# A change to a kernel

A Trainium2 kernel in raw Bass. Each change is traced through the code before it is run; then its result is given, and at the end why.

## The inputs

The reference program's inputs, by name, type and shape:

~~~text
L0_attn_x: float32 [4, 1024, 128]
L0_attn_conv_w: float32 [128, 1, 4]
L0_attn_conv_b: float32 [128]
L0_attn_x_proj_dt_w: float32 [64, 128]
L0_attn_dt_proj_w: float32 [128, 64]
L0_attn_dt_proj_b: float32 [128]
L0_attn_B_proj_w: float32 [16, 128]
L0_attn_C_proj_w: float32 [16, 128]
L0_attn_A_log: float32 [128, 16]
L0_attn_D_param: float32 [128]
L0_ffn_gate_w: float32 [8, 128]
L0_ffn_gate_b: float32 [8]
L0_ffn_w1: float32 [8, 128, 176]
L0_ffn_b1: float32 [8, 176]
L0_ffn_w3: float32 [8, 128, 176]
L0_ffn_b3: float32 [8, 176]
L0_ffn_w2: float32 [8, 176, 128]
L0_ffn_b2: float32 [8, 128]
L0_ffn_sw1: float32 [128, 176]
L0_ffn_sb1: float32 [176]
L0_ffn_sw3: float32 [128, 176]
L0_ffn_sb3: float32 [176]
L0_ffn_sw2: float32 [176, 128]
L0_ffn_sb2: float32 [128]
L0_c: float32 [4, 128]
L0_wmod: float32 [128, 768]
~~~

## The kernel

This version passes the check below. Parts that the changes do not touch are left out, as marked.

~~~python
from contextlib import ExitStack
import concourse.bass as bass
from concourse import mybir
ALU = mybir.AluOpType
ACT = mybir.ActivationFunctionType
AX = mybir.AxisListType
F32 = mybir.dt.float32
BF16 = mybir.dt.bfloat16
U32 = mybir.dt.uint32
F32R = mybir.dt.float32r
HIGH_BITS = 0xFFFFF000
P = 128
CH = 512
SUB = CH // P
NB = 4
L = 1024
NCH = NB * L // CH
NS = 16
TAPS = 4
R = 64
E = 8
H = 176
HR = E * H
HA = HR + H
JR = HR // P
JA = -(-HA // P)
# ... lines 27 to 29 left out
HP = 3
assert HR % P == 0
def width(j):
    return P if j < JA - 1 else LAST
class Chunk:
    def __init__(self, off, i=None, mult=0):
        self.off, self.i, self.mult = off, i, mult
        self.par = off % 2
    def plus(self, d):
        return Chunk(self.off + d, self.i, self.mult)
# ... lines 40 to 49 stand in the diff
        if mix and slot <= JR:
            out.append(("R", slot - 1))
        if scan and slot in SLOT_STATES:
            out.append(("N", SLOT_STATES[slot]))
    if scan:
        out += [("N", n) for n in range(LATE, NS)]
# ... lines 56 to 58 left out
def adaln_kernel(nc, x, conv_w, conv_b, xdt_w, dt_w, dt_b, b_w, c_w, a_log, d_par, gate_w, gate_b,
# ... lines 60 to 63 left out
    with ExitStack() as ctx:
        def sb(name, shape, dt=F32):
            return ctx.enter_context(nc.sbuf_tensor(name, shape, dt))
        def bank(name, dt=F32):
# ... lines 68 to 76 left out
        vec = sb("vec", [P, 32])
        B1, B3, CONVB, DPAR, DTB, SB2 = 0, JA, 2 * JA, 2 * JA + 1, 2 * JA + 2, 2 * JA + 3
# ... lines 79 to 88 left out
        convw_sb = sb("convw_sb", [P, TAPS])
# ... lines 90 to 93 left out
        b2_rows = sb("b2_rows", [3 * E, P])
        b2_rest = sb("b2_rest", [3 * E, P])
        b2_part = sb("b2_part", [3 * E, 3, P], BF16)
# ... lines 97 to 106 stand in the diff
        iota_f = sb("iota_f", [P, E])
        x_sb = sb("x_sb", [P, 2, SUB, P])
        stats = sb("stats", [P, 2, SUB, 6])
# ... lines 110 to 116 left out
        h_t = sb("h_t", [P, 2, TAPS - 1 + CH])
        cv = sb("cv", [P, 2, CH])
        xc = sb("xc", [P, 2, CH])
# ... lines 120 to 125 left out
        dt_sb = sb("dt_sb", [P, CH])
        u_sb = sb("u_sb", [P, 2, CH])
        b_split = sb("b_split", [96, 2, CH], BF16)
        b_rest = sb("b_rest", [96, CH])
        c_rows = sb("c_rows", [32, CH])
        c_all = sb("c_all", [P, NS, CH])
        decay = sb("decay", [P, NS, CH])
        wmod_sb = decay[:, 14:16, :].rearrange("p n t -> p (n t)")[:, 0:6 * P]
        sel_part = decay[0:3 * E, 8:13, :].rearrange("p n t -> p (n t)").bitcast(BF16)[:, 0:3 * JR * P]\
            .rearrange("p (g f) -> p g f", g=3)
        h_s = sb("h_s", [P, HRING, CH])
# ... lines 137 to 153 stand in the diff
        nmax = sb("nmax", [P, SUB])
        ls = sb("ls", [P, SUB, E])
        ge = sb("ge", [P, SUB, E])
# ... lines 157 to 167 left out
        rw_t = sb("rw_t", [3 * E, CH], BF16)
# ... lines 169 to 171 left out
        p1_bank = bank("p1_bank")
        y_bank = bank("y_bank")
        misc = bank("misc")
# ... lines 175 to 202 stand in the diff
        def alone(eng):
            eng.nop(nofuse=True)
        def run(eng, step):
            step(0, Chunk(0), True, False, True)
            with eng.Fori(0, (NCH - 2) // 2) as i:
                step(1, Chunk(1, i, 2), True, True, True)
                step(2, Chunk(2, i, 2), True, True, True)
            step(NCH - 1, Chunk(NCH - 1), True, True, False)
            step(NCH, Chunk(NCH), False, True, False)
        @block.sync
        def _(sp):
            def rows(dst, src, s):
                sp.dma_start(dst, src).then_inc(s, 16)
# ... lines 216 to 218 left out
            sp.wait_ge(vz, 1)
# ... lines 220 to 224 left out
            rows(vec_rows[B3 + JR + 1:B3 + JA, 0:LAST], one(sb3)[:, P:H], wr_in)
            rows(vec_rows[CONVB:CONVB + 1, :], one(conv_b), wr_in)
            rows(vec_rows[DPAR:DPAR + 1, :], one(d_par), wr_in)
            rows(vec_rows[DTB:DTB + 1, :], one(dt_b), wr_in)
            rows(vec_rows[SB2:SB2 + 1, :], one(sb2), wr_in)
            rows(w1_all[:, 0:HR].rearrange("p (e h) -> p e h", e=E), w1.rearrange("e d h -> d e h"), w_in)
            rows(w1_all[:, HR:HA], sw1, w_in)
            rows(w3_all[:, 0:HR].rearrange("p (e h) -> p e h", e=E), w3.rearrange("e d h -> d e h"), w_in)
            rows(w3_all[:, HR:HA], sw3, w_in)
            rows(w2_sb[:, 0:JR, :], w2.rearrange("e h d -> (e h) d").rearrange("(k p) d -> p k d", p=P), w2_in)
            rows(w2_sb[:, JR, :], sw2[0:P, :], w2_in)
# ... lines 236 to 242 stand in the diff
            def save_c(k):
                sp.wait_ge(crow_ready, k.count(1, 1))
                sp.dma_start(c_dram[k.par], c_rows[NS:2 * NS, :]).then_inc(c_dram_in, 16)
                sp.wait_ge(c_dram_in, k.count(16, 16))
                alone(sp)
            def spread_c(k, g):
                if k.i is not None or k.off:
                    sp.wait_ge(cmul, k.count(NS, 4 * g + 4 - NS))
                src = c_dram[k.par, 4 * g:4 * g + 4, :].rearrange("(a n) t -> a n t", a=1)
                sp.dma_start(c_all[:, 4 * g:4 * g + 4, :], src.broadcast_to([P, 4, CH])).then_inc(c_in[g], 16)
            def store(k):
                sp.wait_ge(out_ready, k.count(1, 1))
                alone(sp)
                num = k.off if k.i is None else k.i * k.mult + k.off
                sp.dma_start(out_tok[num], o_sb[:, k.par, :].rearrange("p (s d) -> p s d", s=SUB))\
                  .then_inc(st_out, 16)
                sp.wait_ge(st_out, k.count(16, 16))
                alone(sp)
# ... lines 261 to 263 left out
            def step(number, c, scan, mix, prep):
                if prep:
                    load_x(c.plus(1))
                    save_c(c.plus(1))
                    for g in range(3):
                        spread_c(c.plus(1), g)
                if mix:
                    store(c.plus(-1))
                if prep:
                    spread_c(c.plus(1), 3)
            run(sp, step)
        @block.gpsimd
        def _(pool):
# ... lines 277 to 284 stand in the diff
                               pattern=[[-1, P]], channel_multiplier=1).then_inc(idb_set, 1)
            for g in range(3):
# ... lines 287 to 299 left out
            pool.tensor_tensor(flat, sel_part[:, 0, :], sel_part[:, 1, :], ALU.add).then_inc(sel_e, 1)
            pool.wait_ge(sel_e, 1)
            pool.tensor_tensor(flat, flat, sel_part[:, 2, :], ALU.add).then_inc(sel_e, 1)
            pool.memset(half[:, :], -0.5).then_inc(half_set, 1)
# ... lines 304 to 319 left out
            def add(k, n):
# ... lines 321 to 345 left out
        def _(act):
# ... lines 347 to 357 left out
            for g in range(3):
                act.dma_start(b2_rows[E * g:E * g + E, :], b2).then_inc(wm_in, 16)
# ... lines 360 to 365 stand in the diff
                act.activation(h_t[:, k.par, TAPS - 1:], misc[:, :], ACT.Identity, bias=mod_prep[:, 0:1],
                               scale=mod_prep[:, 1:2]).then_inc(ht_ready, 1)
            def conv_silu(k):
                act.wait_ge(conv_ready, k.count(1, 1))
                act.activation(xc[:, k.par, :], cv[:, 1, :], ACT.Silu, bias=vec[:, CONVB:CONVB + 1])\
                   .then_inc(xc_ready, 1)
            def softplus_ends(k):
                bias = vec[:, DTB:DTB + 1]
                act.wait_ge(zdt_ready, k.count(1, 1))
                act.activation(z_abs[:, :], misc[:, :], ACT.Abs, bias=bias).then_inc(zdt_abs, 1)
                act.activation(z_pos[:, :], misc[:, :], ACT.Relu, bias=bias).then_inc(zdt_used, 1)
            def softplus(k):
                act.wait_ge(zdt_abs, k.count(1, 1))
                act.activation(e_neg[:, :], z_abs[:, :], ACT.Exp, scale=-1.0).then_inc(eneg_ready, 1)
                act.wait_ge(eneg_ready, k.count(1, 1))
                act.activation(e_one[:, :], e_neg[:, :], ACT.Identity, bias=1.0).then_inc(eone_ready, 1)
                act.wait_ge(eone_ready, k.count(1, 1))
                act.activation(l_one[:, :], e_one[:, :], ACT.Ln).then_inc(lone_ready, 1)
            def split_high(k):
                act.wait_ge(bcp_ready, k.count(1, 1))
                act.activation(b_split[:, k.par, :], misc[0:96, :], ACT.Copy).then_inc(bhi_ready, 1)
                act.activation(c_rows[:, :], misc[0:32, :], ACT.Copy).then_inc(crow_ready, 1)
# ... lines 388 to 391 left out
            def decays(k, first, end):
                if first == 0:
                    act.wait_ge(dt_ready, k.count(1, 1))
                    if k.i is None and k.off == 0:
                        act.wait_ge(mod_ps, 1)
                        act.wait_ge(sel_e, 2)
                for n in range(first, end):
                    if k.i is not None or k.off:
                        act.wait_ge(scan_done, k.count(NS, n + 1 - NS))
                    act.activation(decay[:, n, :], dt_sb[:, :], ACT.Exp, scale=a_neg[:, n:n + 1])\
                       .then_inc(decay_ready, 1)
            def u3_tile(k, j):
                m = width(j)
                act.wait_ge(p3_ready, k.count(JA, j + 1))
                if j >= 2:
                    act.wait_ge(z_done, k.count(JA, j - 1))
                act.activation(u3[0:m, j % 2, :], p3_bank[0:m, :], ACT.Identity, bias=vec[0:m, B3 + j:B3 + j + 1])\
                   .then_inc(u3_done, 1)
            def silu_tile(k, j):
                m = width(j)
                act.wait_ge(z_done, k.count(JA, j + 1))
                if j < JR:
                    dst = s_sb[0:m, j % 2, :]
                    if j >= 2:
                        act.wait_ge(hg_done, k.count(JR, j - 1))
                else:
                    dst = hg[0:m, j % HP, :]
# ... lines 419 to 424 stand in the diff
            split_high(Chunk(0))
            split_mid(Chunk(0))
            softplus(Chunk(0))
# ... lines 428 to 444 stand in the diff
                    act.wait_ge(ls_ready, g.count(1, 1))
# ... lines 446 to 451 stand in the diff
                    silu_tile(g, 0)
                    act.wait_ge(rwT_ready, g.count(1, 1))
                    act.activation(rw_t[:, :], misc[0:3 * E, :], ACT.Copy).then_inc(rwt_ready, 1)
                    for slot in range(2, JA + 1):
                        if slot < JA:
# ... lines 457 to 471 stand in the diff
                    conv_silu(p)
# ... lines 473 to 484 stand in the diff
            pe.wait_ge(id_set, 1)
            pe.wait_ge(wm_in, 16 * 13)
            pe.transpose(misc[:, 0:2 * NS + E], proj_rows[:, :], ident[0:2 * NS + E, 0:2 * NS + E])\
              .then_inc(projT, 1)
            pe.transpose(p3_bank[0:R, 0:P], dt_rows[:, :], ident[:, :]).then_inc(dtT, 1)
            pe.wait_ge(cond_ready, 1)
            pe.transpose(in_bank[0][:, 0:NB], cond_act[:, :], ident[0:NB, 0:NB]).then_inc(condT, 1)
            pe.wait_ge(wr_in, 16 * 10)
            pe.transpose(bc_bank[0][:, 0:32], vec_rows[:, :], ident[0:32, 0:32]).then_inc(vecT, 1)
            pe.wait_ge(dtt_ready, 1)
            pe.matmul(y_bank[:, 0:P], xdt_sb[:, :], dt_t[:, :], start=True, stop=True).then_inc(stepw_ps, 1)
            pe.wait_ge(condt_ready, 1)
            for j in range(6):
                mm = pe.matmul(p1_bank[:, NB * j:NB * j + NB], wmod_sb[:, j * P:(j + 1) * P], cond_t[:, :],
                               start=True, stop=True)
            mm.then_inc(mod_ps, 1)
            pe.wait_ge(vec_ready, 1)
            pe.wait_ge(proj_ready, 1)
            pe.wait_ge(mod_ready, 1)
            pe.wait_ge(bcw_ready, 1)
            pe.wait_ge(stepw_ready, 1)
            def tok_to_feat(src):
# ... lines 507 to 516 stand in the diff
                pe.matmul(misc[:, :], step_w[:, :], xc[:, k.par, :], start=True, stop=True).then_inc(zdt_ready, 1)
            def bc_proj(k):
                pe.wait_ge(zdt_used, k.count(1, 1))
                pe.wait_ge(zdt_abs, k.count(1, 1))
                pe.matmul(misc[0:96, :], bc_w[:, :, :].rearrange("p a n -> p (a n)"), xc[:, k.par, :],
                          start=True, stop=True).then_inc(bcp_ready, 1)
            pe.wait_ge(xn1, 1)
            tok_to_feat(xn[:, 0, :, :]).then_inc(xnT1, 1)
# ... lines 525 to 527 left out
            def step(number, c, scan, mix, prep):
# ... lines 529 to 531 left out
                def ring(kind, n):
                    q = order.index((kind, n))
                    if q >= 2:
                        kind0, n0 = order[q - 2]
                        if kind0 == "N":
                            pe.wait_ge(ub_done, c.count(NS, n0 + 1))
# ... lines 538 to 553 left out
                def experts_in(j):
# ... lines 555 to 559 left out
                    for hi, lo, to, done in ((w3_hi, w3_lo, p3_bank, p3_ready), (w1_hi, w1_lo, p1_bank, p1_ready)):
                        if j and done is p1_ready:
                            pe.wait_ge(z_done, g.count(JA, j))
# ... lines 563 to 566 left out
                def experts_out(j):
                    m = width(j)
                    if j < JR:
                        pe.wait_ge(hg_done, g.count(JR, j + 1))
                    else:
                        pe.wait_ge(s_done, g.count(JA, j + 1))
                    pe.matmul(y_bank[:, :], w2_sb[0:m, j, :], hg[0:m, j % HP, :], start=(j == 0),
                              stop=(j == JA - 1)).then_inc(w2_done, 1)
                def prep_transpose():
                    pe.wait_ge(xn1, p.count(1, 1))
                    if mix:
                        pe.wait_ge(rwt_ready, g.count(1, 1))
                    else:
                        pe.wait_ge(brest_ready, p.count(1, 0))
                        pe.wait_ge(crow_ready, p.count(1, 0))
                    tok_to_feat(xn[:, 0, :, :]).then_inc(xnT1, 1)
# ... lines 583 to 590 stand in the diff
                    pe.wait_ge(xn2, g.count(1, 1))
                    pe.wait_ge(x2_done, g.count(1, 1))
                    tok_to_feat(xn[:, 1, :, :]).then_inc(xnT2, 1)
                    pe.wait_ge(h2_ready, g.count(1, 1))
                    for s in range(SUB):
                        mm = pe.matmul(misc[:, s * E:(s + 1) * E], h2_t[:, s * P:(s + 1) * P],
                                       proj_t[:, 2 * NS:2 * NS + E], start=True, stop=True)
                    mm.then_inc(lg_ready, 1)
                for n in range(4, EARLY):
                    state(n)
                if mix:
                    if number == 1:
                        pe.wait_ge(wsplit_ready, 2)
                        pe.wait_ge(w2_in, 16 * 3)
                        pe.wait_ge(sel_e, 2)
                        pe.wait_ge(b2_ready, 1)
# ... lines 607 to 609 left out
                    for s in range(SUB):
                        mm = pe.matmul(misc[0:3 * E, s * P:(s + 1) * P],
                                       rw_part[:, s, :, :].rearrange("p a e -> p (a e)"), ident_b[:, :],
                                       start=True, stop=True)
                    mm.then_inc(rwT_ready, 1)
                    for slot in range(1, JA + 2):
# ... lines 616 to 621 left out
                        if slot in SLOT_STATES:
                            state(SLOT_STATES[slot])
                        if slot == 1 and prep:
                            prep_transpose()
                        if slot >= 2:
                            experts_out(slot - 2)
# ... lines 628 to 636 stand in the diff
                        prep_transpose()
                    for slot in sorted(SLOT_STATES):
                        state(SLOT_STATES[slot])
                        if slot == 9:
                            step_sizes(p)
                        if slot == 10:
                            bc_proj(p)
# ... lines 644 to 654 stand in the diff
            dve.memset(vec_rows[:, :], 0.0).then_inc(vz, 1)
            dve.memset(h_t[:, 0, 0:TAPS - 1], 0.0).then_inc(halo_set, 1)
            dve.wait_ge(projT, 1)
            dve.tensor_copy(proj_t[:, :], misc[:, 0:2 * NS + E]).then_inc(proj_ready, 1)
# ... lines 659 to 661 left out
            dve.tensor_copy(cond_t[:, :], in_bank[0][:, 0:NB]).then_inc(condt_ready, 1)
            dve.wait_ge(vecT, 1)
            dve.tensor_copy(vec[:, :], bc_bank[0][:, 0:32]).then_inc(vec_ready, 1)
# ... lines 665 to 669 left out
            dve.tensor_copy(step_w[:, :], y_bank[:, 0:P]).then_inc(stepw_ready, 1)
            dve.wait_ge(aexp_ready, 1)
            dve.tensor_scalar(a_neg[:, :], a_exp[:, :], -1.0, None, ALU.mult).then_inc(aneg_ready, 1)
            dve.wait_ge(mod_ps, 1)
            dve.tensor_copy(mod[:, :, :].rearrange("p j b -> p (j b)"), p1_bank[:, 0:6 * NB]).then_inc(mod_ready, 1)
            dve.wait_ge(mod_ready, 1)
            for a, j in enumerate((2, 5)):
                dve.tensor_scalar(sign[:, a, :], mod[:, j, :], 0.0, 2.0, ALU.is_ge, ALU.mult).then_inc(mod_a, 1)
                dve.wait_ge(mod_a, 3 * a + 1)
                dve.scalar_tensor_tensor(size[:, a, :], sign[:, a, :], -1.0, mod[:, j, :], ALU.add, ALU.mult)\
                   .then_inc(mod_a, 1)
                dve.wait_ge(mod_a, 3 * a + 2)
                dve.tensor_scalar(size[:, a, :], size[:, a, :], 0.25, None, ALU.max).then_inc(mod_a, 1)
            dve.wait_ge(mod_a, 6)
# ... lines 684 to 698 stand in the diff
            dve.wait_ge(b2_a, 1)
            dve.tensor_tensor(b2_rest[:, :], b2_rows[:, :], b2_part[:, 0, :], ALU.subtract).then_inc(b2_b, 1)
            dve.wait_ge(b2_b, 1)
            dve.tensor_copy(b2_part[:, 1, :], b2_rest[:, :]).then_inc(b2_c, 1)
            dve.wait_ge(b2_c, 1)
            dve.tensor_tensor(b2_part[:, 2, :], b2_rest[:, :], b2_part[:, 1, :], ALU.subtract).then_inc(b2_ready, 1)
            dve.wait_ge(iota_set, 1)
            def moments(k, which, src, s_stats, s_mv, s_ve):
                for s in range(SUB):
                    st = dve.bn_stats(stats[:, which, s, :], src[:, s, :])
                st.then_inc(s_stats, 1)
                dve.wait_ge(s_stats, k.count(1, 1))
                alone(dve)
                for s in range(SUB):
                    ag = dve.bn_aggr(mv[:, which, s, :], stats[:, which, s, :])
                ag.then_inc(s_mv, 1)
                dve.wait_ge(s_mv, k.count(1, 1))
                dve.tensor_scalar(ve[:, which, :], mv[:, which, :, 1], EPS, None, ALU.add).then_inc(s_ve, 1)
            def normalise(k, which, src, s_r, s_nt, s_rstd, s_xn):
                dve.wait_ge(s_r, k.count(1, 1))
                t = nt[:, which, :, :]
                dve.tensor_tensor(t[:, 0, :], r0[:, which, :], r0[:, which, :], ALU.mult).then_inc(s_nt, 1)
                dve.wait_ge(s_nt, k.count(2, 1))
                dve.scalar_tensor_tensor(t[:, 1, :], t[:, 0, :], -0.5, ve[:, which, :], ALU.mult, ALU.mult)\
                   .then_inc(s_nt, 1)
                dve.wait_ge(s_nt, k.count(2, 2))
                dve.scalar_tensor_tensor(rstd[:, which, :], t[:, 1, :], 1.5, r0[:, which, :], ALU.add, ALU.mult)\
                   .then_inc(s_rstd, 1)
                dve.wait_ge(s_rstd, k.count(1, 1))
                for s in range(SUB):
                    ts = dve.tensor_scalar(xn[:, which, s, :], src[:, s, :], mv[:, which, s, 0:1],
                                           rstd[:, which, s:s + 1], ALU.subtract, ALU.mult)
                ts.then_inc(s_xn, 1)
# ... lines 732 to 736 left out
            def convolve(k, t):
                h = h_t[:, k.par, :]
                if t == 0:
                    dve.wait_ge(ht_ready, k.count(1, 1))
                    if k.par == 1:
                        dve.tensor_copy(h[:, 0:TAPS - 1], h_t[:, 0, CH:CH + TAPS - 1]).then_inc(halo, 1)
                        dve.wait_ge(halo, (k.off // 2 + 1) if k.i is None else k.i + k.off // 2 + 1)
                    dve.tensor_scalar(cv[:, 0, :], h[:, 0:CH], convw_sb[:, 0:1], None, ALU.mult)\
                       .then_inc(conv_step, 1)
                else:
                    dve.wait_ge(conv_step, k.count(3, t))
                    dve.scalar_tensor_tensor(cv[:, t % 2, :], h[:, t:t + CH], convw_sb[:, t:t + 1],
                                             cv[:, (t - 1) % 2, :], ALU.mult, ALU.add)\
                       .then_inc(conv_step if t < TAPS - 1 else conv_ready, 1)
            def step_miss(k):
                dve.wait_ge(eone_ready, k.count(1, 1))
                dve.scalar_tensor_tensor(miss[:, :], e_one[:, :], 1.0, e_neg[:, :], ALU.subtract, ALU.subtract)\
                   .then_inc(miss_ready, 1)
            def step_base(k):
                dve.wait_ge(miss_ready, k.count(1, 1))
                dve.tensor_tensor(z_pos[:, :], z_pos[:, :], miss[:, :], ALU.subtract).then_inc(base_ready, 1)
            def step_size(k):
                dve.wait_ge(lone_ready, k.count(1, 1))
# ... lines 760 to 765 stand in the diff
                dve.wait_ge(dt_ready, k.count(1, 1))
                dve.tensor_tensor(u_sb[:, k.par, :], dt_sb[:, :], xc[:, k.par, :], ALU.mult).then_inc(u_ready, 1)
            def b_remainder(k):
                dve.wait_ge(bhi_ready, k.count(1, 1))
                dve.wait_ge(crow_ready, k.count(1, 1))
                dve.tensor_tensor(b_rest[:, :], misc[0:96, :], b_split[:, k.par, :], ALU.subtract)\
                   .then_inc(brest_ready, 1)
            def b_low(k):
                dve.wait_ge(bmid_ready, k.count(2, 2))
                low = b_split[64:96, k.par, :]
# ... lines 776 to 786 left out
            def step(number, c, scan, mix, prep):
# ... lines 788 to 804 left out
                def state_input(n):
# ... lines 806 to 809 left out
                    dve.wait_ge(bb_ready, c.count(NS, n + 1))
                    if n >= 2 or number:
                        dve.wait_ge(scan_done, c.count(NS, n - 1))
                    dve.tensor_tensor(in_bank[n % 2][:, :], u_sb[:, c.par, :], spread("N", n)[:, :], ALU.mult)\
                       .then_inc(ub_done, 1)
                def hidden(j):
                    m = width(j)
                    dve.wait_ge(u3_done, g.count(JA, j + 1))
                    dve.wait_ge(p1_ready, g.count(JA, j + 1))
                    if j >= 2:
                        dve.wait_ge(s_done, g.count(JA, j - 1))
                    dve.scalar_tensor_tensor(z_sb[0:m, j % 2, :], p1_bank[0:m, :],
                                             vec[0:m, B1 + j:B1 + j + 1], u3[0:m, j % 2, :],
                                             ALU.add, ALU.mult).then_inc(z_done, 1)
                def weigh(j):
                    dve.wait_ge(s_done, g.count(JA, j + 1))
                    dve.wait_ge(rwb_ready, g.count(JR, j + 1))
                    if j >= HP:
                        dve.wait_ge(w2_done, g.count(JA, j - HP + 1))
                    dve.tensor_tensor(hg[:, j % HP, :], s_sb[:, j % 2, :], spread("R", j)[:, :],
# ... lines 830 to 863 stand in the diff
                    state_input(n)
                if mix:
                    dve.wait_ge(h2_ready, g.count(1, 1))
                    dve.tensor_scalar(h2_m.bitcast(U32), h2_t[:, :].bitcast(U32), HIGH_BITS, None,
                                      ALU.bitwise_and).then_inc(hh_ready, 1)
                    logits = misc[:, 0:SUB * E].rearrange("p (s e) -> p s e", s=SUB)
                    dve.wait_ge(lg_ready, g.count(1, 1))
                    dve.tensor_reduce(nmax[:, :], logits, AX.X, ALU.max, negate=True).then_inc(nmax_ready, 1)
                    dve.wait_ge(hh_ready, g.count(1, 1))
                    dve.tensor_copy(h2_hi[:, :], h2_m)
                    dve.tensor_tensor(h2_lo[:, :], h2_t[:, :], h2_m, ALU.subtract)\
                       .then_inc(h2s_ready, 1)
                    dve.wait_ge(nmax_ready, g.count(1, 1))
                    dve.tensor_tensor(ls[:, :, :], logits, nmax[:, :].unsqueeze(2).broadcast_to([P, SUB, E]),
                                      ALU.add).then_inc(ls_ready, 1)
# ... lines 879 to 928 left out
                if number == 0:
                    dve.wait_ge(w_in, 16 * 4)
                    for part, whole in ((w1_m, w1_all), (w3_m, w3_all)):
                        dve.tensor_scalar(part.bitcast(U32), whole.bitcast(U32), HIGH_BITS, None,
                                          ALU.bitwise_and).then_inc(whi_ready, 1)
                    for q, (hi, lo, part, whole) in enumerate(((w1_hi, w1_lo, w1_m, w1_all),
                                                               (w3_hi, w3_lo, w3_m, w3_all))):
                        dve.wait_ge(whi_ready, q + 1)
                        dve.tensor_copy(hi[:, :], part)
                        dve.tensor_tensor(lo[:, :], whole, part, ALU.subtract).then_inc(wsplit_ready, 1)
                pending = None
                for slot in range(1, JA + 1):
                    if mix and slot < JA:
                        hidden(slot)
                    if pending is not None:
                        scan_state(pending)
                        pending = None
                    if mix and slot <= JR:
                        weigh(slot - 1)
                    if scan and slot in SLOT_STATES:
# ... lines 949 to 978 stand in the diff
        'L0_ffn_gate_w', 'L0_ffn_gate_b', 'L0_ffn_w1', 'L0_ffn_b1', 'L0_ffn_w3', 'L0_ffn_b3', 'L0_ffn_w2',
        'L0_ffn_b2', 'L0_ffn_sw1', 'L0_ffn_sb1', 'L0_ffn_sw3', 'L0_ffn_sb3', 'L0_ffn_sw2', 'L0_ffn_sb2',
# ... lines 981 to 1000 left out
~~~

## The check

Each version is built for the chip and then run in the instruction-level simulator with its race detector on. The run must end, and the outputs must be finite and agree with the reference within bounds. A version can fail by a data race, a semaphore race, a deadlock, NaN or inf, wrong values, a read of memory that it has not written, or a refusal by the build. The simulator fills memory that was never written with NaN and refuses most reads of bytes that still belong to an earlier tile.

## Change 1, to the kernel above

~~~diff
--- before.py
+++ after.py
@@ -40,10 +40,11 @@
     def count(self, per, extra):
         v = self.off * per + extra
         return v if self.i is None else self.i * (self.mult * per) + v
-EARLY = 5
-SLOT_STATES = {1: 5, 3: 6, 4: 7, 6: 8, 7: 9, 9: 10, 10: 11, 12: 12, 13: 13}
+EARLY = 6
+SLOT_STATES = {1: 6, 2: 7, 4: 8, 6: 9, 8: 10, 9: 11, 10: 12, 11: 13, 12: 14, 13: 15}
 LATE = EARLY + len(SLOT_STATES)
-DECAYS_1, DECAYS_2, DECAYS_3 = 2, 9, 13
+DECAYS_0, DECAYS_1, DECAYS_2, DECAYS_3 = 4, 4, 10, 14
+AT_HT, AT_CONV, AT_SILU, AT_ENDS, AT_SPLIT, AT_MID, AT_SOFT = 2, 2, 6, 8, 8, 9, 9
 def ring_order(scan, mix):
     out = [("N", n) for n in range(EARLY)] if scan else []
     for slot in range(1, JA + 1):
@@ -97,10 +98,14 @@
         mod = sb("mod", [P, 6, NB])
         sign = sb("sign", [P, 2, NB])
         size = sb("size", [P, 2, NB])
-        mods = sb("mods", [P, NB, 7])
+        mods = sb("mods", [P, NB, 8])
         mod_prep = sb("mod_prep", [P, 2])
-        mod_mix = sb("mod_mix", [P, 5])
+        mod_mix = sb("mod_mix", [P, 4])
+        mod_gate = sb("mod_gate", [P, 2])
+        gate_diag = sb("gate_diag", [P, 2, P])
+        probe = sb("probe", [P, 1])
         ident = sb("ident", [P, P])
+        zeros = sb("zeros", [1, CH], BF16)
         ident_b = sb("ident_b", [P, P], BF16)
         sel_state = sb("sel_state", [3 * 32, NS, P], BF16)
         sel_expert = sb("sel_expert", [3 * E, JR, P], BF16)
@@ -137,17 +142,16 @@
         hc = sb("hc", [P, 2, CH])
         carry = sb("carry", [P, NS])
         acc = sb("acc", [P, 2, CH])
-        mix_work = sb("mix_work", [P, 12 + HP, CH])
+        mix_work = sb("mix_work", [P, 11 + HP, CH])
         x2, o_sb = mix_work[:, 0:2, :], mix_work[:, 2:4, :]
-        y_d, v2 = mix_work[:, 4, :], mix_work[:, 5, :]
-        u3, z_sb, s_sb = mix_work[:, 6:8, :], mix_work[:, 8:10, :], mix_work[:, 10:12, :]
-        hg = mix_work[:, 12:, :]
-        v_t = y_d
+        v2 = mix_work[:, 4, :]
+        u3, z_sb, s_sb = mix_work[:, 5:7, :], mix_work[:, 7:9, :], mix_work[:, 9:11, :]
+        hg = mix_work[:, 11:, :]
         h2_m = v2
         w_flat = mix_work[:, :, :].rearrange("p n t -> p (n t)")
         w1_all, w3_all = w_flat[:, 0:HA], w_flat[:, HA:2 * HA]
         w1_m, w3_m = w_flat[:, 2 * HA:3 * HA], w_flat[:, 3 * HA:4 * HA]
-        assert 4 * HA <= (12 + HP) * CH
+        assert 4 * HA <= (11 + HP) * CH
         h2_t = sb("h2_t", [P, CH])
         h2_hi = sb("h2_hi", [P, CH], F32R)
         h2_lo = sb("h2_lo", [P, CH], F32R)
@@ -175,28 +179,28 @@
         misc_t = misc[:, :].rearrange("p (s d) -> p s d", s=SUB)
         names = """w_in wr_in w2_in wm_in vz x_in ones_set id_set idb_set selz sel_s selp sel_e iota_set halo_set
         vecT vec_ready projT proj_ready bcw_ready cond_ready condT condt_ready dtT dtt_ready stepw_ps stepw_ready
-        mod_ps mod_ready mod_a mod_b mods_ready aexp_ready aneg_ready b2_a b2_b b2_c b2_ready modp_set modm_set
+        mod_ps mod_ready mod_a mod_b mods_ready aexp_ready aneg_ready b2_a b2_b b2_c b2_ready modp_set modm_set modg_set
         st1 mv1 ve1 r1 nt1 rstd1 xn1 xnT1 ht_ready halo conv_step conv_ready xc_ready zdt_ready zdt_abs zdt_used
         eneg_ready eone_ready lone_ready lzero_ready miss_ready dt_ready u_ready bcp_ready bhi_ready crow_ready
         brest_ready bmid_ready b_ready c_dram_in decay_ready
         bb_ready ub_done scan_done carry_done cmul acc_step acc_ready
-        w_ready v_ready vT_ready x2_done st2 mv2 ve2 r2 nt2 rstd2 xn2 xnT2 h2_ready hh_ready h2s_ready whi_ready wsplit_ready half_set base_ready lg_ready nmax_ready ls_ready
+        x2_ready x2_done diag_set mods_b st2 mv2 ve2 r2 nt2 rstd2 xn2 xnT2 h2_ready hh_ready h2s_ready whi_ready wsplit_ready half_set base_ready lg_ready nmax_ready ls_ready
         ge_ready gsum_ready grec_ready score_ready biased_ready top_ready topi_ready topf_ready hot_ready hots_ready
         rw_ready rwh_ready rwr_ready rwm_ready r3_ready rwT_ready rwt_ready
-        p3_ready u3_done p1_ready z_done s_done rwb_ready hg_done w2_done v2_ready v2T_ready out_ready
+        p3_ready u3_done p1_ready z_done s_done rwb_ready hg_done w2_done v2_ready out_ps out_ready
         st_out"""
         S = {n: sem(n) for n in names.split()}
         (w_in, wr_in, w2_in, wm_in, vz, x_in, ones_set, id_set, idb_set, selz, sel_s, selp, sel_e, iota_set,
          halo_set, vecT, vec_ready, projT, proj_ready, bcw_ready, cond_ready, condT, condt_ready, dtT, dtt_ready,
          stepw_ps, stepw_ready, mod_ps, mod_ready, mod_a, mod_b, mods_ready, aexp_ready, aneg_ready, b2_a, b2_b,
-         b2_c, b2_ready, modp_set, modm_set, st1, mv1, ve1, r1, nt1, rstd1, xn1, xnT1, ht_ready, halo, conv_step,
+         b2_c, b2_ready, modp_set, modm_set, modg_set, st1, mv1, ve1, r1, nt1, rstd1, xn1, xnT1, ht_ready, halo, conv_step,
          conv_ready, xc_ready, zdt_ready, zdt_abs, zdt_used, eneg_ready, eone_ready, lone_ready, lzero_ready, miss_ready,
          dt_ready, u_ready, bcp_ready, bhi_ready, crow_ready, brest_ready, bmid_ready, b_ready,
-         c_dram_in, decay_ready, bb_ready, ub_done, scan_done, carry_done, cmul, acc_step, acc_ready, w_ready,
-         v_ready, vT_ready, x2_done, st2, mv2, ve2, r2, nt2, rstd2, xn2, xnT2, h2_ready, hh_ready, h2s_ready, whi_ready, wsplit_ready, half_set, base_ready, lg_ready, nmax_ready,
+         c_dram_in, decay_ready, bb_ready, ub_done, scan_done, carry_done, cmul, acc_step, acc_ready,
+         x2_ready, x2_done, diag_set, mods_b, st2, mv2, ve2, r2, nt2, rstd2, xn2, xnT2, h2_ready, hh_ready, h2s_ready, whi_ready, wsplit_ready, half_set, base_ready, lg_ready, nmax_ready,
          ls_ready, ge_ready, gsum_ready, grec_ready, score_ready, biased_ready, top_ready, topi_ready, topf_ready,
          hot_ready, hots_ready, rw_ready, rwh_ready, rwr_ready, rwm_ready, r3_ready, rwT_ready, rwt_ready,
-         p3_ready, u3_done, p1_ready, z_done, s_done, rwb_ready, hg_done, w2_done, v2_ready, v2T_ready,
+         p3_ready, u3_done, p1_ready, z_done, s_done, rwb_ready, hg_done, w2_done, v2_ready, out_ps,
          out_ready, st_out) = S.values()
         c_in = [sem(f"c_in{g}") for g in range(4)]
         block = ctx.enter_context(nc.Block())
@@ -236,7 +240,7 @@
             rows(w2_sb[0:LAST, JR + 1, :], sw2[P:H, :], w2_in)
             def load_x(k):
                 if k.i is not None or k.off >= 2:
-                    sp.wait_ge(x2_done, k.plus(-2).count(1, 1))
+                    sp.wait_ge(x2_ready, k.plus(-2).count(1, 1))
                     alone(sp)
                 num = k.off if k.i is None else k.i * k.mult + k.off
                 sp.dma_start(x_sb[:, k.par, :, :], x_tok[num]).then_inc(x_in, 16)
@@ -277,8 +281,9 @@
             pool.memset(ident[:, :], 0.0).then_inc(ones_set, 1)
             pool.memset(ident_b[:, :], 0.0).then_inc(ones_set, 1)
             pool.memset(sel_state[:, :, :], 0.0).then_inc(ones_set, 1)
+            pool.memset(zeros[:, :], 0.0).then_inc(ones_set, 1)
             pool.memset(sel_part[:, :, :], 1.0).then_inc(ones_set, 1)
-            pool.wait_ge(ones_set, 4)
+            pool.wait_ge(ones_set, 5)
             pool.affine_select(out=ident[:, :], in_=ident[:, :], compare_op=ALU.not_equal, fill=1.0, base=0,
                                pattern=[[-1, P]], channel_multiplier=1).then_inc(id_set, 1)
             pool.affine_select(out=ident_b[:, :], in_=ident_b[:, :], compare_op=ALU.not_equal, fill=1.0, base=0,
@@ -360,6 +365,8 @@
             act.wait_ge(wm_in, 16 * 13)
             act.activation(cond_act[:, :], cond_rows[:, :], ACT.Silu).then_inc(cond_ready, 1)
             act.activation(a_exp[:, :], alog_sb[:, :], ACT.Exp).then_inc(aexp_ready, 1)
+            def load_table(func):
+                act.activation(probe[:, :], aneg_one, func)
             def modulate_prep(k):
                 act.wait_ge(xnT1, k.count(1, 1))
                 act.wait_ge(modp_set, (k.off // 2 + 1) if k.i is None else k.i + k.off // 2 + 1)
@@ -419,6 +426,8 @@
                     act.wait_ge(w2_done, k.count(JA, j - HP + 1))
                 act.activation(dst, z_sb[0:m, j % 2, :], ACT.Silu).then_inc(s_done, 1)
             act.wait_ge(aneg_ready, 1)
+            aneg_one = vec[:, 0:1]
+            act.wait_ge(vec_ready, 1)
             modulate_prep(Chunk(0))
             conv_silu(Chunk(0))
             softplus_ends(Chunk(0))
@@ -428,17 +437,18 @@
             def step(number, c, scan, mix, prep):
                 g, p = c.plus(-1), c.plus(1)
                 if scan:
-                    decays(c, 0, DECAYS_1)
+                    decays(c, DECAYS_0 if number else 0, DECAYS_1)
+                if mix:
+                    act.wait_ge(x2_ready, g.count(1, 1))
+                    act.wait_ge(st2, g.count(1, 1))
+                    act.activation(x2[:, g.par, :], misc[:, :], ACT.Copy).then_inc(x2_done, 1)
+                if scan:
+                    decays(c, DECAYS_1, DECAYS_2)
                 if mix:
                     act.wait_ge(modm_set, (g.off // 2 + 1) if g.i is None else g.i + g.off // 2 + 1)
-                    act.wait_ge(w_ready, g.count(1, 1))
-                    act.activation(v_t, y_d, ACT.Identity, scale=mod_mix[:, 0:1]).then_inc(v_ready, 1)
-                if scan:
-                    decays(c, DECAYS_1, DECAYS_2)
-                if mix:
                     act.wait_ge(xnT2, g.count(1, 1))
-                    act.activation(h2_t[:, :], misc[:, :], ACT.Identity, bias=mod_mix[:, 1:2],
-                                   scale=mod_mix[:, 2:3]).then_inc(h2_ready, 1)
+                    act.activation(h2_t[:, :], misc[:, :], ACT.Identity, bias=mod_mix[:, 0:1],
+                                   scale=mod_mix[:, 1:2]).then_inc(h2_ready, 1)
                 if scan:
                     decays(c, DECAYS_2, DECAYS_3)
                 if mix:
@@ -446,6 +456,7 @@
                     act.activation(ge[:, :, :], ls[:, :, :], ACT.Exp).then_inc(ge_ready, 1)
                 if scan:
                     decays(c, DECAYS_3, NS)
+                load_table(ACT.Silu)
                 if mix:
                     u3_tile(g, 0)
                     u3_tile(g, 1)
@@ -457,15 +468,17 @@
                             u3_tile(g, slot)
                         silu_tile(g, slot - 1)
                         if prep:
-                            if slot == 2:
+                            if slot == AT_HT:
                                 modulate_prep(p)
-                            if slot == 7:
+                            if slot == AT_SILU:
                                 conv_silu(p)
-                            if slot == 9:
+                            if slot == AT_ENDS:
                                 softplus_ends(p)
-                            if slot == 10:
+                            if slot == AT_SPLIT:
                                 split_high(p)
-                            if slot == 11:
+                            if slot == AT_SOFT:
+                                softplus(p)
+                            if slot == AT_MID:
                                 split_mid(p)
                 elif prep:
                     modulate_prep(p)
@@ -473,12 +486,18 @@
                     softplus_ends(p)
                     split_high(p)
                     split_mid(p)
+                    softplus(p)
+                if mix:
+                    act.wait_ge(w2_done, g.count(JA, JA))
+                    act.activation(v2, y_bank[:, :], ACT.Identity, bias=mod_mix[:, 3:4],
+                                   scale=mod_mix[:, 2:3]).then_inc(v2_ready, 1)
                 if prep:
-                    softplus(p)
-                if mix:
-                    act.wait_ge(w2_done, g.count(JA, JA))
-                    act.activation(v2, y_bank[:, :], ACT.Identity, bias=mod_mix[:, 4:5],
-                                   scale=mod_mix[:, 3:4]).then_inc(v2_ready, 1)
+                    decays(p, 0, DECAYS_0)
+                if mix:
+                    act.wait_ge(out_ps, g.count(1, 1))
+                    if number == NCH:
+                        act.wait_ge(st_out, 16 * (NCH - 2))
+                    act.activation(o_sb[:, g.par, :], misc[:, :], ACT.Copy).then_inc(out_ready, 1)
             run(act, step)
         @block.tensor
         def _(pe):
@@ -507,10 +526,12 @@
                 for s in range(SUB):
                     mm = pe.transpose(misc[:, s * P:(s + 1) * P], src[:, s, :], ident[:, :])
                 return mm
-            def feat_to_tok(src):
+            def add_transposed(src, diag):
                 for s in range(SUB):
-                    mm = pe.transpose(misc[:, s * P:(s + 1) * P], src[:, s * P:(s + 1) * P], ident[:, :])
-                return mm
+                    pe.matmul(misc[:, s * P:(s + 1) * P], src[:, s * P:(s + 1) * P], diag,
+                                   start=False, stop=False)
+            def close():
+                return pe.matmul(misc[:, :], zeros[:, 0:P], zeros[:, :], start=False, stop=True)
             def step_sizes(k):
                 pe.wait_ge(xc_ready, k.count(1, 1))
                 pe.wait_ge(ht_ready, k.count(1, 1))
@@ -583,8 +604,18 @@
                 state(0)
                 state(1)
                 if mix:
-                    pe.wait_ge(v_ready, g.count(1, 1))
-                    feat_to_tok(v_t).then_inc(vT_ready, 1)
+                    pe.wait_ge(diag_set, (g.off // 2 + 1) if g.i is None else g.i + g.off // 2 + 1)
+                    if number >= 2:
+                        pe.wait_ge(out_ready, g.count(1, 0))
+                    else:
+                        pe.wait_ge(brest_ready, 2)
+                        pe.wait_ge(crow_ready, 2)
+                    pe.matmul(misc[:, :], ident[:, :], x_sb[:, g.par, :, :].rearrange("p s d -> p (s d)"),
+                              start=True, stop=False)
+                    add_transposed(xc[:, g.par, :], gate_diag[:, 1, :])
+                    pe.wait_ge(acc_step, g.count(NS - 1, NS - 1))
+                    add_transposed(acc[:, g.par, :], gate_diag[:, 0, :])
+                    close().then_inc(x2_ready, 1)
                 state(2)
                 state(3)
                 if mix:
@@ -628,9 +659,9 @@
                         if slot == 3:
                             for q in range(3):
                                 pe.matmul(y_bank[:, :], b2_part[:, q, :], rw_t[:, :], start=False, stop=False)
-                        if slot == 8 and prep:
+                        if slot == AT_SILU + 1 and prep:
                             step_sizes(p)
-                        if slot == 9 and prep:
+                        if slot == AT_ENDS and prep:
                             bc_proj(p)
                 else:
                     if prep:
@@ -644,11 +675,13 @@
                 for n in range(LATE, NS):
                     state(n)
                 if mix:
-                    pe.wait_ge(v2_ready, g.count(1, 1))
                     if prep:
                         pe.wait_ge(brest_ready, p.count(1, 1))
                         pe.wait_ge(crow_ready, p.count(1, 1))
-                    feat_to_tok(v2).then_inc(v2T_ready, 1)
+                    pe.matmul(misc[:, :], ident[:, :], x2[:, g.par, :], start=True, stop=False)
+                    pe.wait_ge(v2_ready, g.count(1, 1))
+                    add_transposed(v2, ident[:, :])
+                    close().then_inc(out_ps, 1)
             run(pe, step)
         @block.vector
         def _(dve):
@@ -684,15 +717,17 @@
             dve.tensor_copy(mods[:, :, 0], mod[:, 0, :])
             dve.tensor_scalar(mods[:, :, 1], mod[:, 1, :], 1.0, None, ALU.add)
             dve.scalar_tensor_tensor(mods[:, :, 2], sign[:, 0, :], -1.0, size[:, 0, :], ALU.add, ALU.mult)
-            dve.tensor_copy(mods[:, :, 3], mod[:, 3, :])
-            dve.tensor_scalar(mods[:, :, 4], mod[:, 4, :], 1.0, None, ALU.add)
-            dve.scalar_tensor_tensor(mods[:, :, 5], sign[:, 1, :], -1.0, size[:, 1, :], ALU.add, ALU.mult)\
+            dve.tensor_copy(mods[:, :, 4], mod[:, 3, :])
+            dve.tensor_scalar(mods[:, :, 5], mod[:, 4, :], 1.0, None, ALU.add)
+            dve.scalar_tensor_tensor(mods[:, :, 6], sign[:, 1, :], -1.0, size[:, 1, :], ALU.add, ALU.mult)\
                .then_inc(mod_b, 1)
             dve.wait_ge(mod_b, 1)
             dve.wait_ge(vec_ready, 1)
-            dve.tensor_scalar(mods[:, :, 6], mods[:, :, 5], vec[:, SB2:SB2 + 1], None, ALU.mult)\
+            dve.tensor_scalar(mods[:, :, 7], mods[:, :, 6], vec[:, SB2:SB2 + 1], None, ALU.mult)\
                .then_inc(mods_ready, 1)
+            dve.tensor_scalar(mods[:, :, 3], mods[:, :, 2], vec[:, DPAR:DPAR + 1], None, ALU.mult).then_inc(mods_b, 1)
             dve.wait_ge(mods_ready, 1)
+            dve.wait_ge(mods_b, 1)
             dve.tensor_copy(mod_prep[:, :], mods[:, 0, 0:2]).then_inc(modp_set, 1)
             dve.wait_ge(wm_in, 16 * 13)
             dve.tensor_copy(b2_part[:, 0, :], b2_rows[:, :]).then_inc(b2_a, 1)
@@ -760,6 +795,8 @@
                 dve.scalar_tensor_tensor(l_one[:, :], e_one[:, :], 1.0, l_one[:, :], ALU.is_gt, ALU.mult)\
                    .then_inc(lzero_ready, 1)
                 dve.wait_ge(base_ready, k.count(1, 1))
+                if k.i is not None or k.off:
+                    dve.wait_ge(decay_ready, k.count(NS, 0))
                 dve.wait_ge(lzero_ready, k.count(1, 1))
                 dve.tensor_tensor(dt_sb[:, :], l_one[:, :], z_pos[:, :], ALU.add).then_inc(dt_ready, 1)
             def scan_input(k):
@@ -830,34 +867,35 @@
                                       ALU.mult).then_inc(hg_done, 1)
                 if number % 2 == 1 and mix:
                     b = g.off // 2 if g.i is None else g.i + g.off // 2
-                    dve.tensor_copy(mod_mix[:, :], mods[:, b, 2:7]).then_inc(modm_set, 1)
+                    dve.tensor_copy(mod_gate[:, :], mods[:, b, 2:4]).then_inc(modg_set, 1)
+                    dve.wait_ge(modg_set, (g.off // 2 + 1) if g.i is None else g.i + g.off // 2 + 1)
+                    dve.tensor_scalar(gate_diag[:, 0, :], ident[:, :], mod_gate[:, 0:1], None, ALU.mult)
+                    dve.tensor_scalar(gate_diag[:, 1, :], ident[:, :], mod_gate[:, 1:2], None, ALU.mult)\
+                       .then_inc(diag_set, 1)
                     if prep:
                         b = p.off // 2 if p.i is None else p.i + p.off // 2
                         dve.tensor_copy(mod_prep[:, :], mods[:, b, 0:2]).then_inc(modp_set, 1)
-                x2_tok = x2[:, g.par, :].rearrange("p (s d) -> p s d", s=SUB)
                 state_input(0)
                 state_input(1)
                 if scan:
                     scan_state(0)
-                if mix:
-                    dve.wait_ge(acc_step, g.count(NS - 1, NS - 1))
-                    dve.scalar_tensor_tensor(y_d, xc[:, g.par, :], vec[:, DPAR:DPAR + 1], acc[:, g.par, :],
-                                             ALU.mult, ALU.add).then_inc(w_ready, 1)
                 state_input(2)
                 if scan:
                     scan_state(1)
                 if mix:
-                    dve.wait_ge(vT_ready, g.count(1, 1))
-                    dve.tensor_tensor(x2_tok, misc_t, x_sb[:, g.par, :, :], ALU.add).then_inc(x2_done, 1)
-                    dve.wait_ge(x2_done, g.count(1, 1))
-                    moments(g, 1, x2_tok, st2, mv2, ve2)
+                    dve.wait_ge(x2_ready, g.count(1, 1))
+                    moments(g, 1, misc_t, st2, mv2, ve2)
+                    if number % 2 == 1:
+                        b = g.off // 2 if g.i is None else g.i + g.off // 2
+                        dve.tensor_copy(mod_mix[:, :], mods[:, b, 4:8]).then_inc(modm_set, 1)
                 state_input(3)
                 if prep:
                     prep_moments(p)
                 if scan:
                     scan_state(2)
                 if mix:
-                    normalise(g, 1, x2_tok, r2, nt2, rstd2, xn2)
+                    dve.wait_ge(x2_done, g.count(1, 1))
+                    normalise(g, 1, x2[:, g.par, :].rearrange("p (s d) -> p s d", s=SUB), r2, nt2, rstd2, xn2)
                 if scan:
                     scan_state(3)
                 for n in range(4, EARLY):
@@ -949,30 +987,22 @@
                         pending = SLOT_STATES[slot]
                         state_input(pending)
                     if prep:
-                        if 4 <= slot < 4 + TAPS:
-                            convolve(p, slot - 4)
-                        if slot == 11:
+                        if AT_CONV <= slot < AT_CONV + TAPS:
+                            convolve(p, slot - AT_CONV)
+                        if slot == AT_SOFT:
                             b_remainder(p)
-                        if slot == 12:
+                            step_miss(p)
+                            step_base(p)
+                        if slot == AT_SOFT + 1:
+                            step_size(p)
+                            scan_input(p)
+                        if slot == AT_SOFT + 2:
                             b_low(p)
                 if scan:
                     for n in range(LATE, NS):
                         state_input(n)
                         scan_state(n - 1)
-                        if prep and n == LATE:
-                            step_miss(p)
-                    if prep:
-                        step_base(p)
                     scan_state(NS - 1)
-                if prep:
-                    step_size(p)
-                    scan_input(p)
-                if mix:
-                    dve.wait_ge(v2T_ready, g.count(1, 1))
-                    if number == NCH:
-                        dve.wait_ge(st_out, 16 * (NCH - 2))
-                    dve.tensor_tensor(o_sb[:, g.par, :].rearrange("p (s d) -> p s d", s=SUB), misc_t, x2_tok,
-                                      ALU.add).then_inc(out_ready, 1)
             run(dve, step)
 _INS = ['L0_attn_x', 'L0_attn_conv_w', 'L0_attn_conv_b', 'L0_attn_x_proj_dt_w', 'L0_attn_dt_proj_w',
         'L0_attn_dt_proj_b', 'L0_attn_B_proj_w', 'L0_attn_C_proj_w', 'L0_attn_A_log', 'L0_attn_D_param',
~~~

### Trace

**Step 1. The diff in order.**
- Schedule constants: EARLY 5→6, ten slot states, LATE becomes 16, new DECAYS_* and AT_*.
- Buffers: `mods` 8 wide, `mod_mix` 4, new `mod_gate`, `gate_diag`, `probe`, `zeros`; `mix_work` one slot shorter, with u3, z_sb, s_sb and hg moved down and y_d/v_t gone.
- Semaphores: w_ready, v_ready, vT_ready, v2T_ready out; modg_set, x2_ready, diag_set, mods_b, out_ps in.
- sync: `load_x` waits x2_ready.
- gpsimd: memset of `zeros`, ones_set 5.
- scalar: `load_table`, x2 copy, prep slots moved, `decays(p, 0, 4)`, output copy.
- tensor: residuals summed in `misc`, closed by a zero matmul.
- vector: new mods columns, gate diagonals, moments from `misc_t`, dt_sb wait, prep moved, end-of-step wait removed.

**Step 2. Names and space.** The names string and the tuple agree at modg_set after modm_set, at x2_ready, x2_done, diag_set, mods_b after acc_ready, and at out_ps before out_ready. Net one more semaphore. Buffers: gate_diag +1024 B, zeros +1024 B, mix_work −2048 B, small ones about +24 B. HA = 1584, so 4·HA = 6336 ≤ 14·512 = 7168. The full total is not printed.

**Step 3. Slots.** HR = 1408, JR = 11, JA = 13. States 0..5 are early, 6..15 sit in slots 1..13, and LATE = 16 empties the late loops. The last vector slot, 13, scans 14, sets pending = 15, and `scan_state(NS - 1)` after the loop scans 15. All 16 are covered if 4 and 5 are scanned before slot 1. `for n in range(4, EARLY)` issues `state_input(4)` and `state_input(5)`; the latter waits scan_done 4 (scan 3), already issued. The scans of 4 and 5 fall in the unprinted lines 879 to 928 and cannot be judged.

**Step 4. Does the PSUM ring hold?** `state(5)` has q = 5 and waits ub_done for 3. In slot 1, R0 waits N4 and N6 waits N5, both issued early on the vector queue. Slot 2: R1 waits hg_done of R0 (slot 1), N7 waits N6 (slot 1). Slot 13: N15 waits N13 (slot 11). No cycle.

**Step 5. Step 0, deadlock?** Tensor keeps literal 9 and 10; both are still keys of SLOT_STATES. Vector slot 9 blocks in `b_remainder` on bhi_ready, which needs `bc_proj` after `state(12)` in slot 10. `state(12)` waits ub_done of N10, and `SLOT_STATES[8]` is 10, so that was issued in slot 8. Scalar then runs split_high, split_mid (brest arrives) and softplus, which gives eone_ready to `step_miss`. It drains.

**Step 6. A middle mixed step, prep chain.** prep_transpose in tensor slot 1, modulate_prep in scalar slot 2, convolve in vector slots 2..5, conv_silu slot 6, step_sizes tensor slot 7, softplus_ends slot 8, bc_proj tensor slot 8, split_high slot 8, then vector slot 9. Scalar slot 9 does softplus before split_mid; vector b_remainder depends only on slot 8, and step_miss on that softplus. Each wait points at work issued no later.

**Step 7. `misc` on the new path.** For number ≥ 2 tensor waits `out_ready g.count(1, 0)`, the earlier chunk's output copy. For number 1 it waits brest_ready 2 and crow_ready 2, the last readers of chunk 1's projection. Vector bn_stats waits x2_ready. Could the scalar copy collide with it? `act.wait_ge(st2, ...)` comes first. The next transpose waits xn2 and x2_done. At the end brest and crow precede the identity matmul, and out_ps precedes the copy. With no prep, the rw_t copy precedes silu_tile(1) on scalar, whose results tensor awaited through hg_done.

**Step 8. Values and written-bits.** ident.T @ x starts the group over 512 columns (one bank) with start=True. xc.T @ diag(gate·D) and acc.T @ diag(gate) add where bits are set. Columns: mods 2 = gate, 3 = gate·D, 4..7 = shift, 1+scale, gate2, gate2·sb2; mod_mix 0..3 match the activation operands. `close` adds a product of zeros, whose memset precedes id_set through ones_set 5.

**Step 9. Diagonal counts.** Number 1: g.off 0, wait 1. Loop i=2: number 5 makes 3 and number 6 asks i+0+1 = 3. Number 7: g.off 6, 4. Number 8: 7//2+1 = 4. Rewriting gate_diag follows the vector queue's wait on the previous x2_ready. mod_mix is rewritten after x2_ready, which stands behind out_ready, hence behind the old v2 read. In the prologue, mods 3 reads mods 2 after mod_b, and both mods_ready and mods_b are awaited.

**Step 10. xc, acc and x_sb reuse.** conv_silu(p) overwrites xc[g.par], but scalar passed x2_ready(g) before. Tensor reads acc after acc_step 15 of g. Chunk c+1 can write that half only after states tensor issues later; the Trainium skill's TensorE page says matmuls complete in program order, so bb_ready covers the earlier reads. load_x(p) waits x2_ready(g) on the closing matmul.

**Step 11. dt_sb and decays.** `decays(p, 0, 4)` waits dt_ready(p) and scan_done per state. step_size(p) waits `decay_ready k.count(NS, 0)`, for p = 1 that is 16, all ScalarE reads of chunk 0. Chunks ≥ 1 start at 4 and reach 16 each. z_pos is rewritten only after scalar has waited dt_ready.

**Step 12. c_rows written earlier, in slot 8.** Is the preceding save_c finished? sync issues load_x(p) only after save_c(c) waited c_dram_in, and x_in(p) leads to xn1(p) and thus to this projection. Ordered.

**Step 13. Waits lost with v2T_ready.** z_sb, next chunk: vector passed x2_done, after scalar's last silu. h2_m over v2: h2_ready follows tensor's v2 reads. o_sb: store(g−2) precedes spread_c(g, 3), whose data leads through acc_step to x2_ready; the last step also waits st_out 96.

**Step 14. Aliased weights and probe.** Scalar writes x2 over w1_all in step 1 after st2, incremented behind the splits; the skill's PSUM page calls the VectorE queue strict FIFO. `probe` reads vec after vec_ready, and vec is fully written.

**Step 15. Weighing.** No printed line gives a certain fault. The riskiest access is the three-engine handover of `misc` around x2, closed by `act.wait_ge(st2, g.count(1, 1))` and tensor's `x2_done` wait. The residual risk lies in the unprinted scans of states 4 and 5. The forecast is a pass.

Verdict before the run: it passes the check (chance of passing: 75 in 100).

### Result

The version failed with a data race.

~~~text
PsumBankConflict: PSUM bank conflict (core 0): PE WRITE(misc) and the earlier Activation READ(misc) both use PSUM bank 7, partitions 0-31, and nothing orders them: the earlier instruction is Activation instruction #178 and engine PE is only synchronized with Activation instructions through #173.
Prior Instruction I-1390 : ACT Activation wait:S[out_ps]>=R[Activation_tmp_1169] out=[dt.float32@mix_work_set+1536:[[7168, 128], [1, 512]]] in=[dt.float32@misc_set:[[512, 128], [1, 512]], 0, 1, 0] func=ActivationFunctionType.Copy  update:S[out_ready]++1
Current Instruction I-1701 :  PE Matmult wait:S[crow_ready]>=2 out=[dt.float32@misc_set:[[512, 128], [1, 512]]] in=[dt.float32@x_sb_set:[[1024, 128], [1, 512]], dt.float32@ident_set:[[128, 128], [1, 128]]] start_tensor_calc=True stop_tensor_calc=False tile_size=(128, 128) tile_position=(0, 0) 
~~~

## Trying a fix

Step 7 of the trace took "number 1" for chunk 1 only. `run` puts `step(1, Chunk(1, i, 2), ...)` inside `Fori`, so the same Python branch also serves chunks 3 and 5. Its added `pe.wait_ge(brest_ready, 2)` and `pe.wait_ge(crow_ready, 2)` are literals, already met from the second pass on. The message's PE matmul, I-1701, carries `crow_ready>=2`: it is the identity matmul on `x_sb` into `misc`. Activation #178, I-1390, waits `out_ps` and is the output copy out of `misc` from the preceding step. PE has seen Activation only through #173, which fits `v2_ready`; four activations of `decays(p, 0, DECAYS_0)` lie between it and #178. A repair can make PE wait for the preceding `out_ready` in number 1 as well, keeping both literals for the first pass, where step 0 made no output. `g.count(1, 0)` is 2i there, hence 0 at i = 0. The other printed branches on `number` in the change hold in every pass.

~~~diff
--- before.py
+++ after.py
@@ -606,7 +606,6 @@
                 if mix:
                     pe.wait_ge(diag_set, (g.off // 2 + 1) if g.i is None else g.i + g.off // 2 + 1)
-                    if number >= 2:
-                        pe.wait_ge(out_ready, g.count(1, 0))
-                    else:
+                    pe.wait_ge(out_ready, g.count(1, 0))
+                    if number == 1:
                         pe.wait_ge(brest_ready, 2)
                         pe.wait_ge(crow_ready, 2)
~~~

With 2i outputs awaited, chunk 3 waits for 2 and chunk 5 for 4, so each identity matmul follows the copy that read `misc`. At i = 0 the wait for 0 passes and the literals guard the projection's readers. No deadlock follows: the copy needs only work PE issued in the preceding step. No space is added. The remaining risk is a second fault in later chunks or in left-out lines. Chance of passing: 86 in 100.

The patched version passed the check.

The run confirms that the register-based wait orders the identity matmul after the preceding output copy on the second and third trips (the first has none before it) and that the version ends without a deadlock; the patched version was not run on a chip. The patch cures the fault and gives up no part of the change. The matmul can no longer overlap the preceding copy, which one `misc` bank requires. The two literals hold nothing back after the first trip. The printed code shows no other place to mend.

## Why change 1 failed

The deciding rule is in `run`: the loop body is emitted once with literals, so `if number >= 2` is settled when the instructions are emitted, and a constant wait met on the first trip orders nothing on later ones when its semaphore is never reset or lowered, as here. Before the change the output read sat on the vector queue ahead of the `w_ready` work, and PE waited `v_ready` behind it.

On a chip, not run, an overlap would hurt: the Trainium skill's PSUM page says a TensorE write against a ScalarE access to the same bank and quadrant raises PSUM_COLLISION and can give wrong data. A late copy could also read the overwritten bank.

The trace in hindsight. Step 7 went wrong. It read the two constants as waits of chunk 1 only and took `number >= 2` to cover all later chunks, as if `number` were the chunk index. Only 0, NCH - 1 and NCH are always true indices; the loop emits 1 and 2 once for three trips, and they match the chunk index on the first trip alone. Putting `Chunk(1, i, 2)` with i = 1 into that branch leaves waits of 2 against the copy of chunk 1.

Step 9 has the same slip in "number 5" and "number 6", which do not exist; its values survive because `g.i` is in the formula. Step 9 is also false where it says that `x2_ready` "stands behind out_ready" for the `mod_mix` rewrite: in the loop that rewrite is emitted only in the `step(1, ...)` body, where PE did not wait `out_ready` before the repair. The rewrite was still ordered, because PE waited `v2_ready` in the step before, ahead of the matmuls that lead to this `x2_ready`.

The change moved the output read to ScalarE, and Step 13, on the lost waits, did not ask what now ordered PE after it. Step 15 named the `st2` handover as riskiest, not this one, and its sentence that no printed line gives a certain fault is false: `run`, the `number >= 2` branch and the output copy on ScalarE are all printed. In the patched version the `number == 1` branch keeps only the constants, and the wait that grows with the trip stands outside it.

To carry over. When a step function is emitted inside a hardware loop, evaluate each `number` branch with the literals the loop passes, and check any constant semaphore wait on the second trip. When a PSUM reader moves to another engine, find the new wait that holds back the next matmul into that bank.
